# A change to a kernel

A Trainium2 kernel in raw Bass. Each change is traced through the code before it is run; then its result is given, and at the end why.

## The inputs

From the reference program:

~~~python
kernel_name = 'mk_hybrid_d1_jaxref_r8_bd9ab5'
~~~

The reference program's inputs, by name, type and shape:

~~~text
L0_attn_a_x: float32 [4, 1024, 256]
L0_attn_a_lora_start_indices: int32 [4]
L0_attn_a_Wq: float32 [256, 256]
L0_attn_a_Aq: float32 [4, 16, 256]
L0_attn_a_Bq: float32 [4, 256, 16]
L0_attn_a_Wk: float32 [256, 256]
L0_attn_a_Ak: float32 [4, 16, 256]
L0_attn_a_Bk: float32 [4, 256, 16]
L0_attn_a_Wv: float32 [256, 256]
L0_attn_a_Av: float32 [4, 16, 256]
L0_attn_a_Bv: float32 [4, 256, 16]
L0_attn_a_Wo: float32 [256, 256]
L0_attn_a_Ao: float32 [4, 16, 256]
L0_attn_a_Bo: float32 [4, 256, 16]
L0_attn_b_w_in: float32 [256, 1288]
L0_attn_b_conv_w: float32 [768, 4]
L0_attn_b_conv_b: float32 [768]
L0_attn_b_dt_bias: float32 [8]
L0_attn_b_A_log: float32 [8]
L0_attn_b_D: float32 [8]
L0_attn_b_norm_w: float32 [512]
L0_attn_b_w_out: float32 [512, 256]
L0_ffn_Wr: float32 [256, 4]
L0_ffn_br: float32 [4]
L0_ffn_Wg: float32 [4, 256, 1024]
L0_ffn_Wu: float32 [4, 256, 1024]
L0_ffn_Wd: float32 [4, 1024, 256]
~~~

## The kernel

This version passes the check below. Parts that the changes do not touch are left out, as marked.

~~~python
from contextlib import ExitStack
import numpy as np
import concourse.bass as bass
from concourse import mybir
F32 = mybir.dt.float32
F32R = mybir.dt.float32r
BF16 = mybir.dt.bfloat16
I32 = mybir.dt.int32
U32 = mybir.dt.uint32
ALU = mybir.AluOpType
ACT = mybir.ActivationFunctionType
AX = mybir.AxisListType.X
P = 128
BATCH, SEQ, D = 4, 1024, 256
DT = D // P
T = SEQ // P
NT = BATCH * T
HEADS, DH = 16, 16
GROUP = 4
GROUPS = HEADS // GROUP
ADAPTERS, RANK = 4, 16
EXPERTS, FF = 4, 1024
SLOTS = NT + EXPERTS - 1
# ... lines 24 to 28 left out
class Semaphores:
    def __init__(self, nc, ctx):
        self.nc, self.ctx, self.held = nc, ctx, {}
    def __call__(self, name):
        if name not in self.held:
            self.held[name] = self.ctx.enter_context(self.nc.semaphore(name))
# ... lines 35 to 42 left out
class Steps:
    def __init__(self, eng, sem, base=0):
        self.eng, self.sem, self.base, self.n = eng, sem, base, 0
    def __call__(self, ins, wait=True):
        ins.then_inc(self.sem, 1)
        self.n += 1
        if wait:
            self.eng.wait_ge(self.sem, self.base + self.n)
def row_stats(nc, step, tiles, stats, mean_var, var_eps, done):
    for t, x in enumerate(tiles):
# ... lines 53 to 59 left out
def attention(nc, X, C, A):
    HALF = T // 2
    UNITS = BATCH * GROUPS
    BUFS = 5
    RING = 7
    BANKS = 4
# ... lines 66 to 71 left out
    NC = len(CHUNKS)
    TOTAL = 2 * UNITS * NC
# ... lines 74 to 81 left out
    def issued_after(N):
        return CUTS[N + 1]
# ... lines 84 to 87 left out
    def cut(at):
        whole = int(at)
        return min(TOTAL, 2 * NC * whole + sum(x <= at - whole for x in chunk_at) // 2 * 2)
    CUTS = [cut(1 + LEAD)] + [cut(1 + U + LEAD + core_at[n]) for U in range(UNITS) for n in range(CORE)]
    def max_piece_after(p):
        N = next(N for N in range(-1, UNITS * CORE) if issued_after(N) >= (p + 1) * NC)
        return N + 2
    MAX_AT = {}
    for p in range(2, 2 * UNITS):
        MAX_AT.setdefault(max_piece_after(p), []).append(p)
    LORA_AT, XT_AT, OUT_AT, QK_AT, V_AT, LORA_O_AT = (1, 4, 9), (6, 7, 12, 13), (15, 17, 19, 21), (3, 5, 7, 9), (3, 5, 7, 9), 13
    def pieces_after(U, n):
        b, s = U // GROUPS, U % GROUPS
        found = [("max", p) for p in MAX_AT.get(U * CORE + n, [])]
        if s == 0 and b + 1 < BATCH and n in LORA_AT:
            found.append(("lora", b + 1, LORA_AT.index(n)))
        if s == 0 and b + 1 < BATCH and n in XT_AT:
            found.append(("xt", b + 1, XT_AT.index(n)))
        if s == 0 and b >= 1 and n in OUT_AT:
            found.append(("out", b - 1, OUT_AT.index(n)))
        if s % 2 == 1 and b + 1 < BATCH and n in QK_AT:
            found.append(("qk", 2 * b + 2 + s // 2, QK_AT.index(n)))
        if s == 2 and b + 1 < BATCH and n in V_AT:
            found.append(("v", b + 1, V_AT.index(n)))
# ... lines 112 to 114 left out
    EARLY = ([("lora", 0, m) for m in range(2)] + [("xt", 0, i) for i in range(4)] + [("qk", 0, i) for i in range(4)] +
             [("lora", 0, m) for m in (2, 3)] + [("v", 0, i) for i in range(4)])
    AMID = {9: ("qk", 1, 0), 17: ("qk", 1, 1), 25: ("qk", 1, 2), 29: ("max", 0), 33: ("qk", 1, 3), 55: ("max", 1)}
    LATE = [("out", BATCH - 1, i) for i in range(4)]
    entries = list(EARLY)
    for k in range(CUTS[0]):
        entries.append(("chunk", k))
        if k in AMID:
            entries.append(AMID[k])
    for U in range(UNITS):
        for n in range(CORE):
            N = U * CORE + n
            entries += [("chunk", k) for k in range(issued_after(N - 1), issued_after(N))]
            entries += pieces_after(U, n)
    entries += LATE
    BANK = {e: i % BANKS for i, e in enumerate(entries)}
    BY_DVE = [e for e in entries if e[0] in ("lora", "out")]
    BY_ACT = [e for e in entries if e[0] in ("xt", "qk", "v", "max")]
    PIECES = [e for e in entries if e[0] != "chunk"]
    PIECE_NO = {e: i for i, e in enumerate(PIECES)}
    ACT_NO = {e: i for i, e in enumerate(BY_ACT)}
    DVE_NO = {e: i for i, e in enumerate(BY_DVE)}
    SELECTS = ([(0, m) for m in range(4)] + [(1, m) for m in range(3)] + [(2, m) for m in range(3)] + [(1, 3)] +
               [(3, m) for m in range(3)] + [(2, 3), (3, 3)])
    SELECT_NO = {e: i for i, e in enumerate(SELECTS)}
    BEFORE = {e: entries[i - BANKS] for i, e in enumerate(entries) if i >= BANKS}
    assert len(BANK) == len(entries)
    with ExitStack() as held, ExitStack() as ctx:
        sems = Semaphores(nc, held)
        def sb(name, shape, dt=F32):
            return ctx.enter_context(nc.sbuf_tensor("a_" + name, shape, dt))
        def sem(name):
            return sems("a_" + name)
        ps_e = ctx.enter_context(nc.psum_tensor("a_ps_e", [P, HEAD_BANKS, 512], F32))
        ps_m = ctx.enter_context(nc.psum_tensor("a_ps_m", [P, BANKS, 512], F32))
        ps_a = ctx.enter_context(nc.psum_tensor("a_ps_a", [P, 512], F32))
# ... lines 151 to 159 left out
        a_cat = sb("a_cat", [64, 4, D])
        low_and_less = sb("low_and_less", [P, 4, D])
        a_sel = low_and_less[0:64]
        w_t = sb("w_t", [P, 4, DT, D])
        b_t = sb("b_t", [64, 4, D])
        w_eff = sb("w_eff", [P, DT, 4, D])
# ... lines 166 to 172 left out
        xn = sb("xn", [P, HALF, D])
        x_t = sb("x_t", [P, DT, SEQ])
        raw = sb("raw", [P, 4, 512])
        swapped = sb("swapped", [P, 2, 512])
        high = sb("high", [P, 2, 512])
        low = sb("low", [P, 2, 512])
        q_st = sb("q_st", [P, BUFS, SEQ], F32R)
        k_st = sb("k_st", [P, BUFS, SEQ], F32R)
        vals = sb("vals", [P, 2, T, (HEADS + 1) * 17])
        peak = sb("peak", [P, 2, 2, T, 2])
        less = sb("less", [P, 2, 2 * T])
        less_t = low_and_less[64:64 + 2 * T, 0].rearrange("p (a q) -> p a q", a=2)
        stats = C["stats"]
        scr = [nc.dram_tensor(f"a_scr_{n}", (2, HEADS // 2, 4, DH, SEQ), F32, kind="Internal").ap() for n in "qk"]
        sums_d = nc.dram_tensor("a_sums", (2, 2, 2, GROUP, 512), F32, kind="Internal").ap()
        inverse_d = nc.dram_tensor("a_inverse", (2, 2, 2 * GROUP, 512), F32, kind="Internal").ap()
# ... lines 189 to 196 left out
        swap_in = [sem(f"swap_in{i}") for i in range(4)]
        rotated, high_ready, low_ready = sem("rotated"), sem("high_ready"), sem("low_ready")
        scr_out = [sem(f"scr_out{i}") for i in range(2)]
        pair_in = [C["sems"](f"rows_pair{i}") for i in range(BUFS)]
        rows_in = [C["sems"](f"rows_top{i}") for i in range(BUFS)]
        score_ps, chunk_max, less_ready = sem("score_ps"), sem("chunk_max"), sem("less_ready")
        shifted_ps, exp_done, masked, pv_done, acc_sb = (
            sem(n) for n in ("shifted_ps", "exp_done", "masked", "pv_done", "acc_sb"))
        sums_out = [sem(f"sums_out{c}") for c in range(2)]
        out_in = [sem(f"out_in{c}") for c in range(2)]
        sums_in = [sem(f"sums_in{c}") for c in range(2)]
        inverse_out = [sem(f"inverse_out{c}") for c in range(2)]
        den_in = [sem(f"den_in{c}") for c in range(2)]
# ... lines 210 to 215 stand in the diff
            x = A["x"]
            for m, name in enumerate("qkvo"):
                sp.dma_start(w_nat[:, m], A["W" + name].rearrange("(t p) d -> p t d", p=P)).then_inc(w_in, 16)
            for half in range(2):
                sp.dma_start(X[:, half * HALF:(half + 1) * HALF], x[:, half * HALF:(half + 1) * HALF]
                             ).then_inc(x_in[0], 16)
            for m, name in enumerate("qkvo"):
                for t in range(2):
                    sp.dma_start(b_nat[:, m, t], A["B" + name][:, t * P:(t + 1) * P, :].rearrange("e p r -> p e r")
                                 ).then_inc(b_in, 16)
            sp.wait_ge(scr_ready, 2)
            for n in range(2):
                for par in range(2):
                    for half in range(2):
                        sp.dma_start(scr[n][par, :, 2, :, half * 512:(half + 1) * 512],
                                     high[:, n]).then_inc(scr_filled, 16)
            def swap(blk, i):
                sp.wait_ge(piece_act, ACT_NO["qk", blk, i] + 1)
                if blk >= 1 or i >= 2:
# ... lines 235 to 247 stand in the diff
                sp.dma_start(sums_d[(U // 2) % 2, c, U % 2], acc[16:P:32, c]).then_inc(sums_out[c], 16)
                if b >= 1 and g < 2:
                    sp.wait_ge(piece_ps, PIECE_NO["out", b - 1, 3] + 1)
                for u in range(GROUP):
                    at = 64 * (g % 2) + DH * u
                    sp.dma_start(out_t[at:at + DH, g // 2, c * 512:(c + 1) * 512], acc[32 * u:32 * u + DH, c]
                                 ).then_inc(out_in[c], 16)
            def gather_sums(U, c):
                B = U // 2
                sp.wait_ge(sums_out[c], 16 * (U + 1))
                if B >= 1:
                    sp.wait_ge(inverse_out[c], 16 * B)
                sp.dma_start(sums[:, c], sums_d[B % 2, c].rearrange("a u (k q) -> (a u k) q", q=32)
                             ).then_inc(sums_in[c], 16)
            def store_inverse(B, c):
                sp.wait_ge(inverted, 2 * B + c + 1)
                sp.dma_start(inverse_d[B % 2, c].rearrange("u (k q) -> (u k) q", q=32), sums[:, c]
                             ).then_inc(inverse_out[c], 16)
            def spread_inverse(B, c):
                sp.wait_ge(inverse_out[c], 16 * (B + 1))
                if B >= 1:
                    sp.wait_ge(normed, 2 * B - 1 + c)
                sp.dma_start(den[:, c], inverse_d[B % 2, c].unsqueeze(1).to_broadcast([2 * GROUP, DH, 512])
                             ).then_inc(den_in[c], 16)
# ... lines 272 to 284 stand in the diff
                for n in range(CORE):
                    if U >= 1 and n == 2:
                        collect(U - 1, 1)
                    if U >= 2 and U % 2 == 0 and n == 4:
                        gather_sums(U - 1, 1)
                    if U >= 2 and U % 2 == 0 and n == 8:
                        store_inverse(U // 2 - 1, 1)
                    if U >= 2 and U % 2 == 0 and n == 10:
                        spread_inverse(U // 2 - 1, 1)
# ... lines 294 to 302 stand in the diff
                        gather_sums(U, 0)
                    if n == 18 and U % 2 == 1:
                        store_inverse(U // 2, 0)
                    if n == 20 and U % 2 == 1:
                        spread_inverse(U // 2, 0)
            collect(UNITS - 1, 1)
            gather_sums(UNITS - 1, 1)
            store_inverse(UNITS // 2 - 1, 1)
            spread_inverse(UNITS // 2 - 1, 1)
            sp.wait_ge(normed, UNITS)
        @block.vector
        def _(dve):
            step = Steps(dve, dve_step)
            step(nc.vector.memset(causal[:, 0:512 - P], 0.0))
# ... lines 317 to 334 left out
            def norm(b, t):
# ... lines 336 to 341 left out
                nc.vector.tensor_scalar(xn[:, t % HALF], X[:, b * T + t], mean_var[:, b * T + t, 0:1],
                                        rstd[:, b * T + t:b * T + t + 1], ALU.subtract, ALU.mult).then_inc(xn_ready, 1)
            def merge(b, m):
# ... lines 345 to 348 left out
                nc.vector.tensor_tensor(w_eff[:, :, m, :], w_t[:, m], ps_m[:, BANK[e]].rearrange("p (t o) -> p t o", t=DT),
                                        ALU.add).then_inc(piece_dve, 1)
            def add_out(b, i):
                e = "out", b, i
                dve.wait_ge(piece_ps, PIECE_NO[e] + 1)
                to = X[:, b * T + 2 * i:b * T + 2 * i + 2]
                nc.vector.tensor_tensor(to, to, ps_m[:, BANK[e]].rearrange("p (t d) -> p t d", t=2), ALU.add
                                        ).then_inc(piece_dve, 1)
            def maxima(k0, k1):
                for k in range(k0, k1):
                    p, (i, c, r) = k // NC, CHUNKS[k % NC]
                    bank, w = BANK["chunk", k], width(k)
                    dve.wait_ge(score_ps, k + 1)
                    if c == i // HALF:
                        nc.vector.tensor_tensor_reduce(ps_m[:, bank, 0:w], ps_m[:, bank, 0:w], causal[:, 512 - w:], 1.0,
                                                       MASKED, ALU.add, ALU.max, peak[:, p % 2, r, i, c:c + 1]
                                                       ).then_inc(chunk_max, 1)
                    else:
                        nc.vector.tensor_reduce(peak[:, p % 2, r, i, c:c + 1], ps_m[:, bank, 0:w], AX, ALU.max
                                                ).then_inc(chunk_max, 1)
                    if k % NC == NC - 1:
                        fold(p)
            def fold(p):
                at = peak[:, p % 2]
                dve.wait_ge(chunk_max, (p + 1) * NC)
# ... lines 374 to 376 left out
                nc.vector.tensor_scalar(less[:, p % 2].rearrange("p (r t) -> p r t", r=2), at[:, :, :, 0], -1.0, None,
# ... lines 378 to 381 left out
            def turn_first(i):
                half = slice(i // 2 * 512, i // 2 * 512 + 512)
                dve.wait_ge(swap_in[i], 32)
                nc.vector.tensor_tensor(raw[:, i], raw[:, i], rope[:, 0, half], ALU.mult).then_inc(dve_step, 1)
                step(nc.vector.tensor_tensor(swapped[:, i % 2], swapped[:, i % 2], rope[:, 1, half], ALU.mult),
# ... lines 387 to 389 left out
                nc.vector.tensor_tensor(raw[:, i], raw[:, i], swapped[:, i % 2], ALU.add).then_inc(rotated, 1)
# ... lines 391 to 408 left out
            for U in range(UNITS):
                b, g = U // GROUPS, U % GROUPS
                more = b + 1 < BATCH
                for n in range(CORE):
                    N = U * CORE + n
                    maxima(issued_after(N - 1), issued_after(N))
                    if g == 0 and more and n in LORA_AT:
                        merge(b + 1, LORA_AT.index(n))
                    if g == 2 and b >= 1 and n == LORA_O_AT:
                        merge(b, 3)
                    if g == 0 and b >= 1 and n in OUT_AT:
                        add_out(b - 1, OUT_AT.index(n))
                    if g == 0 and more and n in (2, 3, 8, 10):
                        t = 2 * (2, 3, 8, 10).index(n)
# ... lines 423 to 428 left out
            invert(UNITS // 2 - 1, 1)
# ... lines 430 to 433 left out
        def _(pool):
            nc.gpsimd.memset(high[:, 0], 0.0).then_inc(scr_ready, 1)
            nc.gpsimd.memset(high[:, 1], 1.0).then_inc(scr_ready, 1)
# ... lines 437 to 440 left out
            def select(b, m):
                if b >= 1:
                    pool.wait_ge(piece_ps, PIECE_NO["lora", b - 1, m] + 1)
                nc.gpsimd.tensor_tensor(a_sel[:, m], a_cat[:, m], picked[:, 3, b:b + 1].to_broadcast([64, D]), ALU.mult
                                        ).then_inc(selected, 1)
            def rotate(blk, i, part):
                half = slice(i // 2 * 512, i // 2 * 512 + 512)
                base = (4 * (blk - 1) + i) * 2
                if part == 0:
                    pool.wait_ge(swap_in[i], 32 * (blk + 1))
                    nc.gpsimd.tensor_tensor(raw[:, i], raw[:, i], rope[:, 0, half], ALU.mult).then_inc(pool_step, 1)
                elif part == 1:
                    nc.gpsimd.tensor_tensor(swapped[:, i % 2], swapped[:, i % 2], rope[:, 1, half], ALU.mult
                                            ).then_inc(pool_step, 1)
                else:
                    pool.wait_ge(pool_step, base + 2)
# ... lines 457 to 463 stand in the diff
                    pool.wait_ge(scr_out[k], 96 * (blk + 1))
                if p == 0:
                    pool.wait_ge(scr_filled, 16 * 8)
                if p >= BUFS:
                    pool.wait_ge(shifted_ps, ((p - BUFS) // 2 + 1) * 2 * CORE)
                for n, to in enumerate((q_st, k_st)):
                    pool.dma_start(to[:, p % BUFS, :],
                                   scr[n][blk % 2, 2 * (p % 4):2 * (p % 4) + 2].rearrange("h c d q -> (h c d) q")
                                   ).then_inc(pair_in[p % BUFS], 16)
            def put_rows(p):
                pool.wait_ge(piece_act, ACT_NO["max", p] + 1)
                pool.wait_ge(chunk_max, (p + 1) * NC)
                for r in range(2):
                    pool.dma_start(q_st[64 * r + 32:64 * r + 33, p % BUFS, :],
                                   less_t[r * T:(r + 1) * T, p % 2, :]).then_inc(rows_in[p % BUFS], 16)
# ... lines 479 to 504 left out
            for i in range(4):
                for part in range(3):
                    rotate(1, i, part)
# ... lines 508 to 513 left out
            ROPE_AT = {6: (0, 0), 7: (0, 1), 8: (0, 2), 9: (1, 0), 10: (1, 1), 11: (1, 2), 12: (2, 0), 13: (2, 1),
                       14: (2, 2), 15: (0, 3), 17: (1, 3), 19: (3, 0), 21: (3, 1), 23: (3, 2)}
            for U in range(UNITS):
                b, g = U // GROUPS, U % GROUPS
                more = b + 1 < BATCH
                for n in range(CORE):
                    if DIAG[n // 2]:
                        mask(U, n)
                    if g % 2 == 1 and more and n in ROPE_AT:
                        i, part = ROPE_AT[n]
                        if part < 3:
                            rotate(2 * b + 2 + g // 2, i, part)
                        else:
                            remainder(2 * b + 2 + g // 2, i)
                    if g % 2 == 0 and U >= 2 and (U - 1) // GROUPS + 1 < BATCH and n in (1, 4):
                        remainder((U - 1) // GROUPS * 2 + 2 + (U - 1) % GROUPS // 2, 2 + (1, 4).index(n))
                    if n == 0 and U >= 1 and U + 1 < UNITS:
                        load(2 * (U + 1) + 1)
                    if n == 14 and U + 2 < UNITS:
# ... lines 533 to 543 left out
            scale(UNITS // 2 - 1, 1)
        @block.scalar
        def _(act):
            def evacuate(e):
                act.wait_ge(piece_ps, PIECE_NO[e] + 1)
                what, k, i = e[0], e[1], e[-1]
                bank = ps_m[:, BANK[e]]
                if what == "xt":
                    if k >= 1 and i == 0:
                        act.wait_ge(piece_ps, max(PIECE_NO["qk", 2 * k - 1, 3], PIECE_NO["v", k - 1, 3]) + 1)
                    nc.scalar.copy(x_t[:, i % 2, i // 2 * 512:i // 2 * 512 + 512], bank).then_inc(piece_act, 1)
                elif what == "qk":
                    if k >= 1:
                        act.wait_ge(low_ready, 4 * (k - 1) + i + 1)
                    nc.scalar.copy(raw[:, i], bank).then_inc(piece_act, 1)
                elif what == "v":
                    if k >= 2 and i == 0:
                        act.wait_ge(pv_done, (k - 1) * GROUPS * NS)
                    if k == 0 and i == 0:
                        act.wait_ge(ones_ready, 1)
                    to = vals[:, k % 2, 2 * i:2 * i + 2].rearrange("p t (h c) -> p t h c", c=17)[:, :, 0:HEADS, 0:DH]
                    nc.scalar.copy(to, bank.rearrange("p (t h d) -> p t h d", t=2, h=HEADS)).then_inc(piece_act, 1)
                else:
                    if k >= 2:
                        act.wait_ge(rows_in[(k - 2) % BUFS], 32 * ((k - 2) // BUFS + 1))
                    nc.scalar.copy(less_t[:, k % 2], bank[0:2 * T, 0:P]).then_inc(piece_act, 1)
            def round_high(blk, i):
                act.wait_ge(rotated, 4 * blk + i + 1)
                if blk == 0 and i == 0:
# ... lines 573 to 579 stand in the diff
                    act.wait_ge(sums_out[c], 16 * U)
                    act.wait_ge(out_in[c], 64 * U)
                nc.scalar.copy(acc[:, c], ps_a[:]).then_inc(acc_sb, 1)
            def exponential(U, n):
                N = U * CORE + n
                if N >= RING:
                    act.wait_ge(pv_done, (N - RING) // 2 + 1)
                q0 = begin(n // 2)
                for r in range(2):
                    act.wait_ge(shifted_ps, 2 * N + r + 1)
                    nc.scalar.activation(probs[:, N % RING, r, q0:], ps_e[:, (2 * N + r) % HEAD_BANKS, q0:], ACT.Exp,
                                         scale=DH ** -0.5).then_inc(exp_done, 1)
            act.dma_start(starts_i[:], A["starts"].rearrange("(a n) -> a n", a=1).to_broadcast([64, ADAPTERS])
                          ).then_inc(tables_in, 16)
            for m, name in enumerate("qkvo"):
                act.dma_start(a_cat[:, m], A["A" + name].rearrange("e r d -> (e r) d")).then_inc(tables_in, 16)
            for m in range(4):
                act.wait_ge(wt_ps, m + 1)
                nc.scalar.copy(w_t[:, m], ps_e[:, m % HEAD_BANKS, :].rearrange("p (t d) -> p t d", t=DT)).then_inc(wt_sb, 1)
            act.dma_start(rope[:], A["rope"]).then_inc(rope_in, 16)
            for m in range(4):
                act.wait_ge(wt_ps, 5 + m)
                nc.scalar.copy(b_t[:, m], ps_e[0:64, (4 + m) % HEAD_BANKS, 0:D]).then_inc(wt_sb, 1)
# ... lines 603 to 608 left out
            for k in range(CUTS[0]):
                if k in AMID:
                    evacuate(AMID[k])
                if k in (25, 33, 41, 49):
                    round_high(1, (25, 33, 41, 49).index(k))
            for U in range(UNITS):
                b, g = U // GROUPS, U % GROUPS
                more = b + 1 < BATCH
                for n in range(CORE):
# ... lines 618 to 625 left out
                    if g % 2 == 1 and more and n in (11, 14, 21):
                        round_high(2 * b + 2 + g // 2, (11, 14, 21).index(n))
                    if g % 2 == 0 and U >= 2 and (U - 1) // GROUPS + 1 < BATCH and n == 2:
                        round_high((U - 1) // GROUPS * 2 + 2 + (U - 1) % GROUPS // 2, 3)
            take_sums(UNITS - 1, 1)
        @block.tensor
        def _(pe):
            ident = C["ident"]
            pe.wait_ge(w_in, 16 * 4)
            for m in range(4):
                if m >= HEAD_BANKS:
                    pe.wait_ge(wt_sb, m - HEAD_BANKS + 1)
                for d in range(DT):
                    for o in range(2):
                        last = nc.tensor.transpose(ps_e[:, m % HEAD_BANKS, d * D + o * P:d * D + o * P + P],
# ... lines 641 to 649 left out
            def bank_of(e):
                if e in BEFORE:
                    old = BEFORE[e]
                    if old[0] == "chunk":
                        pe.wait_ge(chunk_max, old[1] + 1)
# ... lines 655 to 658 left out
                return ps_m[:, BANK[e]]
            def low_rank(b, m):
# ... lines 661 to 664 left out
                for d in range(DT):
                    last = nc.tensor.matmul(bank[:, d * D:(d + 1) * D], a_sel[:, m, d * P:(d + 1) * P], b_t[:, m],
                                            start=(d == 0), stop=(d == DT - 1), skip_group_check=True)
                last.then_inc(piece_ps, 1)
            def turn_x(b, i):
                bank = bank_of(("xt", b, i))
                d, half = i % 2, i // 2
                pe.wait_ge(xn_ready, b * T + half * HALF + HALF)
# ... lines 673 to 675 left out
            def project(blk, i):
                bank = bank_of(("qk", blk, i))
                b, k, m, half = blk // 2, blk % 2, i % 2, i // 2
                pe.wait_ge(piece_act, ACT_NO["xt", b, 2 * half + 1] + 1)
                pe.wait_ge(piece_dve, DVE_NO["lora", b, m] + 1)
                for d in range(DT):
                    last = nc.tensor.matmul(bank, w_eff[:, d, m, k * P:(k + 1) * P],
                                            x_t[:, d, half * 512:(half + 1) * 512], start=(d == 0), stop=(d == DT - 1))
                last.then_inc(piece_ps, 1)
            def values(b, i):
# ... lines 686 to 688 left out
                for t in range(2):
                    for d in range(DT):
                        last = nc.tensor.matmul(bank[:, t * D:(t + 1) * D], x_t[:, d, (2 * i + t) * P:(2 * i + t + 1) * P],
                                                w_eff[:, d, 2], start=(d == 0), stop=(d == DT - 1))
                last.then_inc(piece_ps, 1)
            def project_out(b, i):
# ... lines 695 to 697 left out
                for t in range(2):
                    for d in range(DT):
                        last = nc.tensor.matmul(bank[:, t * D:(t + 1) * D],
# ... lines 701 to 703 left out
            def turn_less(p):
                bank = bank_of(("max", p))
                pe.wait_ge(less_ready, p + 1)
                nc.tensor.transpose(bank[0:2 * T, 0:P], less[:, p % 2], ident).then_inc(piece_ps, 1)
# ... lines 708 to 720 left out
            def scores(k):
                p, (i, c, _) = k // NC, CHUNKS[k % NC]
                banks = [bank_of(("chunk", k + r)) for r in range(2)]
                if k % NC == 0:
                    pe.wait_ge(pair_in[p % BUFS], 32 * (p // BUFS + 1))
                w = width(k)
                for r in range(2):
                    nc.tensor.matmul(banks[r][:, 0:w], q_st[rows(r), p % BUFS, i * P:(i + 1) * P],
                                     k_st[rows(r), p % BUFS, 512 * c:512 * c + w], start=True, stop=True
                                     ).then_inc(score_ps, 1)
            def shifted(U, n):
# ... lines 732 to 734 left out
                if n < 2:
                    pe.wait_ge(rows_in[p % BUFS], 32 * (p // BUFS + 1))
                if N >= 1:
                    pe.wait_ge(exp_done, max(2 * N + 2 - HEAD_BANKS, 1))
                for r in range(2):
                    nc.tensor.matmul(ps_e[:, (2 * N + r) % HEAD_BANKS, q0:], k_st[rows(r), p % BUFS, j * P:(j + 1) * P],
                                     q_st[rows(r), p % BUFS, 512 * c + q0:512 * (c + 1)], start=True, stop=True
                                     ).then_inc(shifted_ps, 1)
            def weigh(U, m):
                c, j = STEPS[m]
                b, g = U // GROUPS, U % GROUPS
                pe.wait_ge(exp_done, 2 * (U * CORE + 2 * m + 2))
                pe.wait_ge(masked, 2 * (U * sum(DIAG) + sum(DIAG[:m + 1])))
                if m == 0 and g == 0:
                    pe.wait_ge(piece_act, ACT_NO["v", b, 3] + 1)
                if j == 0 and (U, m) != (0, 0):
                    pe.wait_ge(acc_sb, 2 * U + c)
                q0 = begin(m)
                for u in range(GROUP):
                    h = g * GROUP + u
                    last = nc.tensor.matmul(ps_a[32 * u:32 * u + 32, q0:], vals[:, b % 2, j, 17 * h:17 * h + 32],
# ... lines 756 to 761 stand in the diff
                scores(k)
                if k + 1 in AMID:
                    piece(AMID[k + 1])
            for U in range(UNITS):
                for n in range(CORE):
                    N = U * CORE + n
                    shifted(U, n)
                    for k in range(issued_after(N - 1), issued_after(N), 2):
                        scores(k)
                    for e in pieces_after(U, n):
# ... lines 772 to 777 stand in the diff
                piece(e)
        ctx.close()
        sems.clear("a_")
def routed_ffn(nc, X, C, F, name):
    FT = FF // P
    HALVES = 2
    PER = NT // HALVES
    XE = 4
    MARKS = 3
    with ExitStack() as held, ExitStack() as ctx:
        sems = Semaphores(nc, held)
        def sb(n, shape, dt=F32):
            return ctx.enter_context(nc.sbuf_tensor(name + n, shape, dt))
        def sem(n):
            return sems(name + n)
        ps_g = ctx.enter_context(nc.psum_tensor(name + "ps_g", [P, 2, 512], F32))
        ps_u = ctx.enter_context(nc.psum_tensor(name + "ps_u", [P, 2, 512], F32))
        ps_h = ctx.enter_context(nc.psum_tensor(name + "ps_h", [P, 2, 512], F32))
        ps_x = ctx.enter_context(nc.psum_tensor(name + "ps_x", [P, 512], F32))
        ps_y = ctx.enter_context(nc.psum_tensor(name + "ps_y", [P, 512], F32))
        w_gu = sb("w_gu", [P, EXPERTS, DT, 2, FF])
        w_hi = sb("w_hi", [P, EXPERTS, DT, 2 * FF], F32R)
        w_d = sb("w_d", [P, EXPERTS, FT, D])
        w_r = sb("w_r", [P, DT, 32])
        lanes = sb("lanes", [P, 1 + P])
        b_r = sb("b_r", [P, EXPERTS])
# ... lines 804 to 806 left out
        logits = sb("logits", [P, NT, EXPERTS])
        w_sums = sb("w_sums", [P, EXPERTS])
        shift = sb("shift", [P, NT, EXPERTS])
        best = sb("best", [P, NT])
        expd = sb("expd", [P, NT, EXPERTS])
        top_w = sb("top_w", [P, NT])
        hot = sb("hot", [P, NT, EXPERTS])
        taken = sb("taken", [P, NT])
        hot_b = sb("hot_b", [P, NT, EXPERTS], BF16)
# ... lines 816 to 818 left out
        upto = sb("upto", [P, NT, EXPERTS])
        place = sb("place", [P, NT, EXPERTS])
        over = sb("over", [P, EXPERTS, NT])
        tiles = sb("tiles", [P, EXPERTS])
        first = sb("first", [P, EXPERTS])
# ... lines 824 to 845 left out
        hid_t = flat[:, 0:FF]
        rows = flat[:, FF:FF + 2 * D].rearrange("p (a d) -> p a d", a=2)
        xe = flat[:, free:free + XE * D].rearrange("p (a d) -> p a d", a=XE)
        xe_n = flat[:, free + XE * D:free + (XE + 2) * D].rearrange("p (a d) -> p a d", a=2)
        gate, hid = (flat[:, free + (XE + 2) * D + FF * k:free + (XE + 2) * D + FF * (k + 1)] for k in range(2))
        xe_hi = sb("xe_hi", [P, D], F32R)
        xe_lo = sb("xe_lo", [P, D], F32R)
        warm = sb("warm", [P, 1])
        loaded, saved, cleared, wd_in = (sem(n) for n in ("loaded", "saved", "cleared", "wd_in"))
        w_in = [sem(f"w_in{e}") for e in range(EXPERTS)]
# ... lines 856 to 874 left out
        PIECES = [(e, d) for e in range(EXPERTS) for d in range(DT)]
# ... lines 876 to 878 left out
        block = ctx.enter_context(nc.Block())
        @block.sync
        def _(sp):
            sp.wait_ge(cleared, 1)
            sp.dma_start(w_r[:, :, 0:EXPERTS], F["Wr"].rearrange("(t p) e -> p t e", p=P)).then_inc(loaded, 16)
            sp.dma_start(b_r[:], F["br"].rearrange("(a e) -> a e", a=1).to_broadcast([P, EXPERTS])).then_inc(loaded, 16)
            sp.dma_start(lanes[:], F["lanes"]).then_inc(loaded, 16)
            for e in range(EXPERTS):
                for k, w in enumerate(("Wg", "Wu")):
# ... lines 888 to 892 left out
            for e in range(EXPERTS):
                sp.dma_start(w_d[:, e], F["Wd"][e].rearrange("(t p) d -> p t d", p=P)).then_inc(wd_in, 16)
# ... lines 895 to 901 left out
        def _(dve):
# ... lines 903 to 907 left out
            step(nc.vector.tensor_copy(before_b[:], C["before"]))
# ... lines 909 to 915 left out
            def lower(n):
                e, d = PIECES[n]
                dve.wait_ge(hi_ready, n + 1)
                nc.vector.tensor_tensor(columns(e)[:, d].bitcast(F32R), columns(e)[:, d], w_hi[:, e, d].bitcast(F32),
                                        ALU.subtract).then_inc(lo_ready, 1)
            for b in range(BATCH):
                moments(b)
            def all_experts(v):
                return v.unsqueeze(2).to_broadcast([P, NT, EXPERTS])
            dve.wait_ge(sums_ps, 1)
            nc.vector.tensor_copy(w_sums[:], ps_y[:, 0:EXPERTS]).then_inc(sums_taken, 1)
# ... lines 927 to 929 left out
            per_tile = [P, NT, EXPERTS]
# ... lines 931 to 933 left out
            step(nc.vector.tensor_tensor(shift[:], b_r[:].unsqueeze(1).to_broadcast(per_tile), shift[:], ALU.subtract))
            def scores(h):
                some = slice(h * PER, (h + 1) * PER)
                dve.wait_ge(turned_ps, h + 1)
                step(nc.vector.tensor_tensor(
                    logits[:, some].rearrange("p (u k) e -> p u k e", k=4),
                    (ps_x, ps_y)[h][:].rearrange("p (k u c) -> p u k c", k=4, u=4)[:, :, :, 0:EXPERTS],
                    rstd[:, some].rearrange("p (u k) -> p u k", k=4).unsqueeze(3).to_broadcast([P, 4, 4, EXPERTS]),
# ... lines 942 to 950 left out
            nc.vector.tensor_tensor(logits[:], logits[:], all_experts(best[:]), ALU.subtract).then_inc(shifted, 1)
# ... lines 952 to 954 left out
            for e in range(1, EXPERTS):
# ... lines 956 to 959 left out
            totals = ps_g[:, 1, 0:P].rearrange("p (t e) -> p t e", e=EXPERTS)
            for e in range(EXPERTS):
                step(nc.vector.tensor_tensor_scan(upto[:, :, e], ones[:], totals[:, :, e], 0.0, ALU.mult, ALU.add),
                     wait=e + 1 == EXPERTS)
            step(nc.vector.tensor_tensor(place[:], upto[:], totals, ALU.subtract))
            step(nc.vector.tensor_tensor(place[:], place[:], ps_g[:, 0, 0:P].rearrange("p (t e) -> p t e", e=EXPERTS),
                                         ALU.add))
            step(nc.vector.tensor_tensor(over[:], upto[:, NT - 1, :].unsqueeze(2).to_broadcast([P, EXPERTS, NT]),
                                         C["tile_tokens"].unsqueeze(1).to_broadcast([P, EXPERTS, NT]), ALU.is_gt))
            step(nc.vector.tensor_reduce(tiles[:], over[:], AX, ALU.add))
            step(nc.vector.memset(first[:], 0.0))
            for e in range(1, EXPERTS):
                step(nc.vector.tensor_tensor(first[:, e:e + 1], first[:, e - 1:e], tiles[:, e - 1:e], ALU.add))
            step(nc.vector.tensor_scalar(over[:, :, 0], first[:], float(P), None, ALU.mult))
            step(nc.vector.tensor_tensor(place[:], place[:], over[:, :, 0].unsqueeze(1).to_broadcast([P, NT, EXPERTS]),
# ... lines 975 to 995 left out
            for e in range(2, EXPERTS):
# ... lines 997 to 1005 left out
            def weights():
# ... lines 1007 to 1010 left out
                step(nc.vector.tensor_tensor(part_w[:, 0], top_w[:], part_b[:, 0], ALU.subtract))
                step(nc.vector.tensor_copy(part_b[:, 1], part_w[:, 0]))
                step(nc.vector.tensor_tensor(part_w[:, 1], part_w[:, 0], part_b[:, 1], ALU.subtract))
# ... lines 1014 to 1030 left out
            def center(j):
# ... lines 1032 to 1034 left out
                nc.vector.tensor_scalar(xe_n[:, j % 2], xe[:, j % XE], xe_mv[:, j % 2, 0:1], xe_rs[:, j % 2:j % 2 + 1],
                                        ALU.subtract, ALU.mult).then_inc(xe_normed, 1)
            def take(j):
                dve.wait_ge(xe_ps, j + 1)
                nc.vector.tensor_copy(xe_hi[:], ps_x[:, 0:D]).then_inc(xe_sb, 1)
                dve.wait_ge(xe_sb, j + 1)
                nc.vector.tensor_tensor(xe_lo[:], ps_x[:, 0:D], xe_hi[:].bitcast(F32), ALU.subtract
                                        ).then_inc(xe_split, 1)
            def combine(j):
                dve.wait_ge(up_ps, j + 1)
                dve.wait_ge(gate_sb, j + 1)
                nc.vector.tensor_tensor(hid, gate, ps_u[:].rearrange("p b f -> p (b f)"), ALU.mult
# ... lines 1047 to 1050 left out
            def result(j):
# ... lines 1052 to 1054 left out
                nc.vector.scalar_tensor_tensor(rows[:, j % 2], ps_y[:, 0:D], scale[:, j:j + 1], xe[:, j % XE], ALU.mult,
# ... lines 1056 to 1124 left out
        def _(act):
            def raise_high(n):
                e, d = PIECES[n]
                act.wait_ge(w_in[e], 32)
                nc.scalar.copy(w_hi[:, e, d], columns(e)[:, d]).then_inc(hi_ready, 1)
            def turned(g):
# ... lines 1131 to 1133 left out
                nc.scalar.copy(xn_t[:, :, g % 4], (ps_g, ps_u)[g % 2][:]).then_inc(xt_sb, 1)
            def take_logits(h):
# ... lines 1136 to 1138 left out
                nc.scalar.copy(logits_t, ps_h[:, h]).then_inc(logits_sb, 1)
# ... lines 1140 to 1161 left out
            def hidden(j):
                act.wait_ge(ht_ps, j + 1)
                nc.scalar.copy(hid_t[:, 512:1024], ps_h[:, 1]).then_inc(ht_hi, 1)
# ... lines 1165 to 1168 left out
        def _(pe):
# ... lines 1170 to 1215 left out
            def find(which, to, done):
                for t in range(NT):
                    if which == 0 and t % T == 0:
                        pe.wait_ge(row_ready, t // T + 1)
                    last = nc.tensor.matmul(to[:, 0:MARKS * SLOTS], at_row[:, t],
# ... lines 1221 to 1233 left out
            def up(j, e):
# ... lines 1235 to 1238 left out
                for k, ps, done in ((0, ps_g, gate_ps), (1, ps_u, up_ps)):
                    for c in range(FF // 512):
                        col = k * FF + c * 512
                        high = w_hi[:, bass.ds(e, 1), :, col:col + 512]
                        low = w_gu[:, bass.ds(e, 1), :, k, c * 512:(c + 1) * 512].bitcast(F32R)
                        terms = [(xe_hi, high), (xe_hi, low), (xe_lo, high)]
                        for n, (x, w) in enumerate(terms):
                            if x is xe_lo and col == 0:
# ... lines 1247 to 1252 left out
            def down(j, e):
                pe.wait_ge(ht_lo, j + 1)
                pe.wait_ge(ht_hi, j + 1)
                if j == 0:
                    pe.wait_ge(wd_in, 16 * EXPERTS)
# ... lines 1258 to 1260 left out
                for f in range(FT):
                    last = nc.tensor.matmul(ps_y[:, 0:D], hid_t[:, f * P:(f + 1) * P],
# ... lines 1263 to 1265 left out
            def turn_hidden(j):
                pe.wait_ge(hid_ready, j + 1)
                for f in range(FT):
                    last = nc.tensor.transpose(ps_h[:, f // 4, (f % 4) * P:(f % 4 + 1) * P], hid[:, f * P:(f + 1) * P],
                                               ident)
                last.then_inc(ht_ps, 1)
            def expert_of(j):
                return pe.value_load(owner_i[0:1, j:j + 1], min_val=0, max_val=EXPERTS - 1)
# ... lines 1274 to 1287 left out
def mamba(nc, X, C, M):
# ... lines 1289 to 1294 left out
    with ExitStack() as ctx:
        def sb(n, shape, dt=F32):
            return ctx.enter_context(nc.sbuf_tensor("m_" + n, shape, dt))
        def sem(n):
            return C["sems"]("m_" + n)
        def ps(n, banks=1):
            return ctx.enter_context(nc.psum_tensor("m_ps_" + n, [P, banks, 512], F32))
        ps_r, ps_t, ps_b, ps_y, ps_o, ps_s, ps_z = ps("r", 2), ps("t"), ps("b"), ps("y"), ps("o"), ps("s"), ps("z")
        w_in = sb("w_in", [P, DT, IN_PROJ])
        w_out = sb("w_out", [P, ZT, D])
# ... lines 1305 to 1315 left out
        xn = sb("xn", [P, T, D])
# ... lines 1317 to 1343 left out
        acs_d = nc.dram_tensor("m_acs_rows", (2, T, MHEADS, P), F32, kind="Internal").ap()
# ... lines 1345 to 1360 left out
        block = ctx.enter_context(nc.Block())
# ... lines 1362 to 1365 left out
        def _(sp):
            sp.dma_start(w_in[:], M["w_in"].rearrange("(t p) e -> p t e", p=P)).then_inc(loaded, 16)
            sp.dma_start(w_out[:], M["w_out"].rearrange("(t p) d -> p t d", p=P)).then_inc(loaded, 16)
            with nc.allow_non_contiguous_dma(reason="a few hundred words of parameters"):
# ... lines 1370 to 1372 left out
                for k in range(2):
                    sp.dma_start(skip[k * HDIM:(k + 1) * HDIM, :],
                                 M["D"].rearrange("(a t two) -> two a t", a=1, two=2)[k].to_broadcast([HDIM, ZT])
# ... lines 1376 to 1401 left out
        def _(dve):
# ... lines 1403 to 1407 left out
            def norm(b, t):
# ... lines 1409 to 1412 left out
                nc.vector.tensor_scalar(xn[:, t], X[:, N], mean_var[:, N, 0:1], rstd[:, N:N + 1], ALU.subtract, ALU.mult
# ... lines 1414 to 1439 left out
            def more_sizes(b):
# ... lines 1441 to 1444 left out
                step(nc.vector.tensor_tensor(r, e, r, ALU.subtract))
# ... lines 1446 to 1452 left out
            def sums(b):
# ... lines 1454 to 1461 left out
                nc.vector.tensor_tensor(acs[:, 1], two[:, 1], acs[:, 0], ALU.subtract).then_inc(sums_ready, 1)
# ... lines 1463 to 1500 left out
            def last(N):
# ... lines 1502 to 1504 left out
                nc.vector.scalar_tensor_tensor(X[:, N], ps_z[:, 0, 0:D], rms[:], X[:, N], ALU.mult, ALU.add
# ... lines 1506 to 1539 left out
        def _(pool):
            pool.wait_ge(stats_ready, 1)
            inverse_root(nc, rstd[:], var_eps[:], C).then_inc(rstd_ready, 1)
            def keep(b, t):
                N = b * T + t
                pool.wait_ge(xn_ready, N + 1)
                nc.gpsimd.tensor_tensor(X[:, N], X[:, N], xn[:, t], ALU.add).then_inc(xn_added, 1)
# ... lines 1547 to 1566 left out
            for t in range(T):
                keep(0, t)
            for b in range(BATCH):
# ... lines 1570 to 1576 left out
                for t in range(T):
# ... lines 1578 to 1582 left out
                    if b + 1 < BATCH:
                        keep(b + 1, t)
            root(NT - 1)
        @block.scalar
        def _(act):
            def turned_x(b, i):
# ... lines 1589 to 1592 left out
                nc.scalar.copy(xn_t[:, i % 2, i // 2 * 512:i // 2 * 512 + 512], ps_r[:, 1]).then_inc(xt_sb, 1)
# ... lines 1594 to 1599 left out
            def channels(b, n):
                c = ORDER[n]
                for k, bank in enumerate((ps_y, ps_o)):
# ... lines 1603 to 1606 left out
                    nc.scalar.copy(pre[:, n % 2, 3 + 512 * k:3 + 512 * (k + 1)], bank[:, 0])
# ... lines 1608 to 1631 left out
            def keys(b, t):
# ... lines 1633 to 1636 left out
                nc.scalar.copy(b_tok[:], ps_b[:, 0, P:2 * P]).then_inc(b_ready, 1)
# ... lines 1638 to 1643 left out
            def turned(N):
# ... lines 1645 to 1647 left out
                nc.scalar.copy(y_t[:], ps_r[:, 0]).then_inc(yt_sb, 1)
# ... lines 1649 to 1654 left out
            for b in range(BATCH):
# ... lines 1656 to 1675 left out
                for t in range(T):
# ... lines 1677 to 1682 left out
                    if b + 1 < BATCH and t in XT_AT:
                        turned_x(b + 1, XT_AT.index(t))
# ... lines 1685 to 1689 left out
        def _(pe):
            ident = C["ident"]
            def turn_x(b, i):
                d, half = i % 2, i // 2
                pe.wait_ge(xn_ready, b * T + (half + 1) * HALF)
                if i >= 1:
                    pe.wait_ge(xt_sb, 4 * b + i)
                for t in range(HALF):
                    one = nc.tensor.transpose(ps_r[:, 1, t * P:(t + 1) * P], xn[:, half * HALF + t, d * P:(d + 1) * P],
# ... lines 1699 to 1709 left out
            def channels(b, n):
                c = ORDER[n]
                for k, bank in enumerate((ps_y, ps_o)):
# ... lines 1713 to 1789 left out
            def output(N):
# ... lines 1791 to 1793 left out
                for k in range(ZT):
                    one = nc.tensor.matmul(ps_z[:, 0, 0:D], y_t[:, k * P:(k + 1) * P], w_out[:, k], start=(k == 0),
# ... lines 1796 to 1801 left out
            for b in range(BATCH):
# ... lines 1803 to 1818 left out
                for t in range(T):
# ... lines 1820 to 1833 left out
                    if b + 1 < BATCH and t in XT_AT:
                        turn_x(b + 1, XT_AT.index(t))
# ... lines 1836 to 1844 left out
    rope = np.stack([np.repeat(cos, 2, 1), np.stack([-sin, sin], -1).reshape(SEQ, DH)], 0).astype(np.float32)
    rope = np.ascontiguousarray(np.tile(rope.transpose(2, 0, 1), (P // DH, 1, 1)))
    neg = np.stack([np.where(i[None, :] > i[:, None], MASKED, 0.0), np.where(i[None, :] < i[:, None], MASKED, 0.0)], 1)
    table = np.zeros((P, CONSTS), np.float32)
    table[:, 0:P] = np.eye(P)
    table[:, P:3 * P] = neg.reshape(P, 2 * P)
    table[:, 3 * P:4 * P] = (i[:, None] < i[None, :])
    table[:, 4 * P:5 * P] = (i[:, None] <= i[None, :])
    table[:, 5 * P] = i // RANK
    table[:, 5 * P + 1:5 * P + 1 + SLOTS] = np.arange(SLOTS)
    table[:, 5 * P + 1 + SLOTS:5 * P + 1 + SLOTS + NT] = P * np.arange(NT)
    table[:, CONSTS - 1] = -0.5
    lanes = np.concatenate([i[:, None], np.tile(i[None, :], (P, 1))], 1).astype(np.float32)
    return {"const_table": table, "const_rope": rope, "const_lanes": lanes}
# ... lines 1859 to 1867 stand in the diff
            "upto": table[:, 4 * P:5 * P],
            "minus_half": table[:, CONSTS - 1:CONSTS],
            "adapter": table[:, 5 * P:5 * P + 1],
            "slot_no": table[:, 5 * P + 1:5 * P + 1 + SLOTS],
            "tile_tokens": table[:, 5 * P + 1 + SLOTS:CONSTS - 1],
# ... lines 1873 to 1878 stand in the diff
            def _(sp):
                sp.dma_start(table[:], I["const_table"]).then_inc(begun, 16)
                sp.wait_ge(begun, 16)
        for phase in phases:
            phase(nc, X, C, I, out)
# ... lines 1884 to 1889 stand in the diff
    def phase(nc, X, C, I, out):
        F = {k: I["L0_ffn_" + k] for k in ("Wr", "br", "Wg", "Wu", "Wd")}
        F["lanes"] = I["const_lanes"]
        F["x_rows"] = nc.dram_tensor(which + "x_rows", (NT * P, D), F32, kind="Internal").ap()
        F["turn"] = ("g1_", "g2_").index(which)
        F["y_rows"] = (nc.dram_tensor(which + "y_rows", (NT * P, D), F32, kind="Internal").ap() if F["turn"] == 0
                       else out.rearrange("b s d -> (b s) d"))
        routed_ffn(nc, X, C, F, which)
    return phase
def phase_mamba(nc, X, C, I, out):
    mamba(nc, X, C, {k: I["L0_attn_b_" + k]
                     for k in ("w_in", "conv_w", "conv_b", "dt_bias", "A_log", "D", "norm_w", "w_out")})
PHASES = [phase_attention, phase_ffn("g1_"), phase_mamba, phase_ffn("g2_")]
def kernel(**inputs):
# ... lines 1904 to 1907 left out
    I = {k: nc.dram_tensor(k, a.shape, mybir.dt.from_np(a.dtype), kind="ExternalInput").ap()
         for k, a in arrays.items()}
    out = nc.dram_tensor("out", (BATCH, SEQ, D), F32, kind="ExternalOutput").ap()
    program(nc, I, out, PHASES)
    return run_bass_kernel_spmd(nc, [arrays], core_ids=[0]).results[0]["out"]
~~~

## The check

Each version is built for the chip and then run in the instruction-level simulator with its race detector on. The run must end, and the outputs must be finite and agree with the reference within bounds. A version can fail by a data race, a semaphore race, a deadlock, NaN or inf, wrong values, a read of memory that it has not written, or a refusal by the build. The simulator fills memory that was never written with NaN and refuses most reads of bytes that still belong to an earlier tile. The race detector takes semaphore waits and drains, with what follows from them, as order. Queue order serves between TensorE's matmuls and transposes, except in the row-tile case below; on another engine it does not order a compute instruction's write after an earlier compute instruction's read, whatever the distance. It also counts as data races, when nothing orders them, two engines on one PSUM bank and 32-partition quadrant, reads included; two matmuls from different row tiles of one tiling mode into one bank and quadrant; and two Pool instructions in which different Q7 cores both read or both write the same 16 partitions, the cores being counted from each operand's start partition. A wait on an engine's compute instruction covers its earlier compute instructions. Most reads of SBUF or PSUM bytes last written under another tensor's name are refused, padding included.

## Change 1, to the kernel above

~~~diff
--- before.py
+++ after.py
@@ -210,6 +210,16 @@
         inverted, normed = sem("inverted"), sem("normed")
         def rows(r):
             return slice(64 * r, 64 * r + 64)
+        def parts(blk, i):
+            return high[:, i % 2], low[:, i % 2]
+        def keep(eng, blk, i):
+            eng.wait_ge(low_ready, 4 * blk + i + 1)
+            n, half = i % 2, i // 2
+            to = scr[n][blk % 2, :, :, :, half * 512:(half + 1) * 512]
+            hi, lo = parts(blk, i)
+            for c, part in enumerate(((hi, hi, None, lo), (hi, lo, None, hi))[n]):
+                if part is not None:
+                    eng.dma_start(to[:, c], part).then_inc(scr_out[i % 2], 16)
         block = ctx.enter_context(nc.Block())
         @block.sync
         def _(sp):
@@ -235,13 +245,6 @@
                     sp.wait_ge(rotated, 4 * blk + i - 1)
                 for odd in range(2):
                     sp.dma_start(swapped[1 - odd:P:2, i % 2], raw[odd:P:2, i]).then_inc(swap_in[i], 16)
-            def keep(blk, i):
-                sp.wait_ge(low_ready, 4 * blk + i + 1)
-                n, half = i % 2, i // 2
-                to = scr[n][blk % 2, :, :, :, half * 512:(half + 1) * 512]
-                for c, part in enumerate(((high, high, None, low), (high, low, None, high))[n]):
-                    if part is not None:
-                        sp.dma_start(to[:, c], part[:, i % 2]).then_inc(scr_out[i % 2], 16)
             def collect(U, c):
                 sp.wait_ge(acc_sb, 2 * U + c + 1)
                 b, g = U // GROUPS, U % GROUPS
@@ -272,13 +275,13 @@
             for i in range(4):
                 swap(0, i)
             for i in range(4):
-                keep(0, i)
+                keep(sp, 0, i)
             for b in range(1, BATCH):
                 sp.dma_start(X[:, b * T:(b + 1) * T], x[:, b * T:(b + 1) * T]).then_inc(x_in[b], 16)
             for i in range(4):
                 swap(1, i)
             for i in range(4):
-                keep(1, i)
+                keep(sp, 1, i)
             for U in range(UNITS):
                 b, g = U // GROUPS, U % GROUPS
                 more = b + 1 < BATCH
@@ -294,9 +297,9 @@
                     if g % 2 == 1 and more and n in (4, 6, 8, 11):
                         swap(2 * b + 2 + g // 2, (4, 6, 8, 11).index(n))
                     if g % 2 == 1 and more and n in (17, 19):
-                        keep(2 * b + 2 + g // 2, (17, 19).index(n))
+                        keep(sp, 2 * b + 2 + g // 2, (17, 19).index(n))
                     if g % 2 == 0 and U >= 2 and (U - 1) // GROUPS + 1 < BATCH and n in (3, 6):
-                        keep((U - 1) // GROUPS * 2 + 2 + (U - 1) % GROUPS // 2, 2 + (3, 6).index(n))
+                        keep(sp, (U - 1) // GROUPS * 2 + 2 + (U - 1) % GROUPS // 2, 2 + (3, 6).index(n))
                     if n == (22 if g == 0 else 11):
                         collect(U, 0)
                     if n == 13 and U % 2 == 1:
@@ -457,7 +460,8 @@
                     nc.gpsimd.tensor_tensor(raw[:, i], raw[:, i], swapped[:, i % 2], ALU.add).then_inc(rotated, 1)
             def remainder(blk, i):
                 pool.wait_ge(high_ready, 4 * blk + i + 1)
-                nc.gpsimd.tensor_tensor(low[:, i % 2], raw[:, i], high[:, i % 2], ALU.subtract).then_inc(low_ready, 1)
+                hi, lo = parts(blk, i)
+                nc.gpsimd.tensor_tensor(lo, raw[:, i], hi, ALU.subtract).then_inc(low_ready, 1)
             def load(p):
                 blk = p // 4
                 for k in range(2):
@@ -573,7 +577,7 @@
                     act.wait_ge(scr_filled, 16 * 8)
                 if blk >= 1 or i >= 2:
                     act.wait_ge(scr_out[i % 2], 48 * (2 * blk + i // 2))
-                nc.scalar.copy(high[:, i % 2].bitcast(F32R), raw[:, i]).then_inc(high_ready, 1)
+                nc.scalar.copy(parts(blk, i)[0].bitcast(F32R), raw[:, i]).then_inc(high_ready, 1)
             def take_sums(U, c):
                 act.wait_ge(pv_done, U * NS + (FIRST_HALF, SECOND_HALF)[c])
                 if U >= 1:
@@ -756,6 +760,12 @@
                                             probs[:, (U * CORE + 2 * m + u // 2) % RING, u % 2, q0:], start=(j == 0),
                                             stop=(j == HALF * (c + 1) - 1), tile_position=(0, 32 * u))
                 last.then_inc(pv_done, 1)
+            last_bank = BANK["chunk", TOTAL - 1]
+            assert all(BANK[e] != last_bank for e in entries[entries.index(("chunk", TOTAL - 1)) + 1:-len(LATE)])
+            def keep_warm():
+                pe.wait_ge(chunk_max, TOTAL)
+                nc.tensor.matmul(ps_m[:, last_bank], q_st[:, (2 * UNITS - 1) % BUFS, 0:P],
+                                 k_st[:, (2 * UNITS - 1) % BUFS, 0:512], start=True, stop=True)
             for e in EARLY:
                 piece(e)
             for k in range(0, CUTS[0], 2):
@@ -772,6 +782,8 @@
                         piece(e)
                     if n % 2 == 0 and N >= 4:
                         weigh((N - 4) // CORE, (N - 4) % CORE // 2)
+                    if issued_after(N - 2) == TOTAL:
+                        keep_warm()
             for m in (NS - 2, NS - 1):
                 weigh(UNITS - 1, m)
             for e in LATE:
@@ -1859,9 +1871,12 @@
 CONSTS = 5 * P + 1 + SLOTS + NT + 1
 def program(nc, I, out, phases):
     with ExitStack() as ctx:
+        with ExitStack() as under:
+            hid = [under.enter_context(nc.sbuf_tensor("hidden_" + k, [P, FF], F32R)) for k in ("high", "less")]
         X = ctx.enter_context(nc.sbuf_tensor("x_res", [P, NT, D], F32))
         table = ctx.enter_context(nc.sbuf_tensor("table", [P, CONSTS], F32))
         C = {
+            "hid": hid,
             "ident": table[:, 0:P],
             "neg": table[:, P:3 * P].rearrange("p (a k) -> p a k", a=2),
             "before": table[:, 3 * P:4 * P],
@@ -1873,6 +1888,7 @@
         }
         C["stats"] = ctx.enter_context(nc.sbuf_tensor("row_statistics", [P, NT, 6], F32))
         C["sems"] = Semaphores(nc, ctx)
+        C["wd_rows"] = nc.dram_tensor("down_rows", (EXPERTS * P, 2 * FF // P * D), F32, kind="Internal").ap()
         C["begun"] = begun = ctx.enter_context(nc.semaphore("begun"))
         with nc.Block() as block:
             @block.sync
@@ -1884,6 +1900,7 @@
 def phase_attention(nc, X, C, I, out):
     A = {k: I["L0_attn_a_" + k] for k in ("Wq", "Wk", "Wv", "Wo", "Aq", "Ak", "Av", "Ao", "Bq", "Bk", "Bv", "Bo")}
     A["x"] = I["L0_attn_a_x"].rearrange("b (t p) d -> p (b t) d", p=P)
+    A["Wd"] = I["L0_ffn_Wd"]
     A["starts"], A["rope"] = I["L0_attn_a_lora_start_indices"], I["const_rope"]
     attention(nc, X, C, A)
 def phase_ffn(which):
~~~

### Trace

1. Hunks in order.
 - `parts` and `keep(eng, blk, i)` are added at attention scope. They touch `high`, `low`, `scr`, `low_ready` and `scr_out`.
 - The old SP-local `keep` is removed.
 - Four `keep` calls now pass `sp`.
 - Pool's `remainder` takes `hi, lo` from `parts`.
 - ACT's `round_high` writes `parts(blk, i)[0]`.
 - PE gains `last_bank`, an assert, and `keep_warm()`. That function reads `q_st`, `k_st` and writes one `ps_m` bank.
 - The unit loop calls `keep_warm` when `issued_after(N - 2) == TOTAL`.
 - `program` allocates and frees two `hidden_` SBUF tensors before `X`, and stores them in `C["hid"]`.
 - The DRAM tensor `down_rows` is added.
 - `A["Wd"]` is added.

2. Does the moved `keep` alter any transfer? `parts` returns `high[:, i % 2], low[:, i % 2]`. The old code indexed `part[:, i % 2]` at the DMA. For i=0 (n=0) the tuple `(hi, hi, None, lo)` gives components 0, 1, 3 from high, high, low. For i=3 (n=1, half=1) `(hi, lo, None, hi)` gives high, low, high. These are the same three DMAs of 16 on `scr_out[i % 2]`, so `48 * (2 * blk + i // 2)` in `round_high` still counts right. Every call passes `sp`, so the queue is the same too. The names `low_ready`, `scr_out` and `scr` are bound before the block. This closes with identical instructions.

3. `remainder` subtracts `hi` from `raw[:, i]` into `lo`, with the same operands as the removed line. `round_high` bitcasts the same slice to F32R. Nothing moves here.

4. `hid` allocation: `under` closes before `x_res` is allocated, so the bytes are reused. Does any printed line write or read `C["hid"]`, `A["Wd"]` or `C["wd_rows"]`? None does, so no bytes come to be last written under the `hidden_` names by a printed line. Space during the short life is 2 × 1024 × 4 = 8 KiB per partition, freed before anything else. This is harmless on the printed lines.

5. `keep_warm`, PSUM side. It writes `ps_m[:, last_bank]`, the bank of chunk TOTAL-1. Does an engine still read that bank? `pe.wait_ge(chunk_max, TOTAL)` follows DVE's reduction of the last chunk. The assert says that no entry after that chunk, except LATE, uses this bank. Earlier users of the bank were released by `bank_of` for that chunk. The LATE `out` pieces come later on PE, and their `piece_ps` increment stands behind the warm matmuls in issue order. The output is 512 fp32 columns, one bank, so the shape is legal. No PSUM conflict is found.

6. `keep_warm`, deadlock. All TOTAL chunks have been issued by N-2, DVE's `maxima` for them needs only `score_ps`, and those matmuls are ahead on PE. The wait can be met.

7. `keep_warm`, SBUF side. UNITS = BATCH*GROUPS = 4*4 = 16, so `2 * UNITS - 1` = 31, and 31 % BUFS = 31 % 5 = 1. The stationary operand is `q_st[:, 1, 0:128]`, all 128 partitions. The moving operand is `k_st[:, 1, 0:512]`, all 128 partitions. Who fills slot 1 for piece 31? `load(31)` does: two heads × 4 components × 16 = 128 partitions, awaited by PE in `scores` through `pair_in[1]`. So the bytes are written under their own name, and the base data has landed.

8. Who else writes slot 1? `put_rows(31)` does: `pool.dma_start(q_st[64 * r + 32:64 * r + 33, p % BUFS, :], ...)`, that is partitions 32 and 96 of slot 1, all 1024 columns, so columns 0 to 127 are included. The warm matmul reads partitions 32 and 96 at columns 0:128. The question is whether something orders the two.

9. What `put_rows(31)` waits for: `piece_act` at `ACT_NO["max", 31] + 1`, and `chunk_max` at 32*NC = TOTAL. The second wait protects the score matmuls, which read those rows earlier, because DVE's reduction follows them. The warm matmul itself carries no increment, and `put_rows` waits on nothing that comes after it.

10. Where the pieces fall on PE. Let N0 be the first N with `issued_after(N) >= TOTAL`. `max_piece_after(31)` returns N0 + 2. The call condition `issued_after(N - 2) == TOTAL` first holds at N = N0 + 2. In that iteration the order on PE is `shifted`, any scores (none), `pieces_after` with `("max", 31)` and so `turn_less(31)`, perhaps `weigh`, then `keep_warm`. So the transpose that releases `put_rows(31)` is issued just before the first warm matmul.
 - After `turn_less(31)` increments `piece_ps`, ACT copies `less_t`, `piece_act` rises, and Pool starts the two DMAs.
 - PE meanwhile goes to `keep_warm`, whose wait `chunk_max >= TOTAL` was already needed for `less_ready` at 32, so it does not delay.

11. Does PE wait for `rows_in` of piece 31 before the first `keep_warm`? The wait is in `shifted`: `if n < 2: pe.wait_ge(rows_in[p % BUFS], 32 * (p // BUFS + 1))`. The line setting p is left out, but `weigh` takes heads u//2 from step 2m + u//2, so the two pairs of a unit alternate with n and piece 31 is first needed in U = 15 with n below 2. That wait cannot come before `turn_less(31)` on PE, since the rows it waits for depend on that transpose; otherwise the passing kernel would hang. At iteration N0 + 2, `shifted` precedes the piece, so the wait for piece 31 lies in a later iteration. The warm matmul of N0 + 2 thus lies between `turn_less(31)` and that wait.

12. Finding: on the printed lines nothing keeps the first `keep_warm`'s read of partitions 32 and 96 of `q_st` slot 1 apart from `put_rows(31)`, which writes them by DMA. No printed semaphore wait leads from the matmul to the DMA, and none from the DMA's `rows_in` to this matmul. The same holds for any further warm matmul before the `shifted` wait. The position of the `put_rows` call is left out, but the missing edge does not depend on it: a later place on Pool still carries no wait on these matmuls. Could the later PE `piece_ps` or `shifted_ps` waits on Pool give it? `load(p)` waits on `shifted_ps` for `(p - BUFS) // 2 + 1` units, which for p=31 is 14 units and so up to U=13. N0 + 2 is at the end of U = 14 or close to it. Those counts are not shown to reach the warm matmul.

13. `k_st` slot 1: `put_rows` as printed writes `q_st` only. Nothing further is found there. The result of the warm matmul is discarded, so no value would differ.

14. Weighing. The `keep` refactor and the new allocations are inert. The warm matmul is sound in PSUM, but reads all 128 partitions of a slot of which two rows are still to be overwritten, ordered by `chunk_max` alone. The forecast is a data race between the TensorE read and the Pool-queue DMA write on `q_st`. It depends on the left-out Pool schedule only if that holds `put_rows(31)` behind a later PE increment.

Verdict before the run: it fails with a data race (chance of passing: 7 in 100).

### Result

The version deadlocked.

~~~text
DeadlockException: Deadlock detected!
simulate(): machine quiescent with 33 timeline(s) still parked — deadlock:
  core 0 I-158: parked on SemWait { wait: SyncWait { sync_type: semaphore, id: 150, ant_name: Some("a_acc_sb"), wait_mode: sem_ge_imm, wait_value: Some(1), wait_reg: None }, receive_overhead_ns: 0 }
  core 0 I-2750: parked on SemWait { wait: SyncWait { sync_type: semaphore, id: 147, ant_name: Some("a_exp_done"), wait_mode: sem_ge_imm, wait_value: Some(4), wait_reg: None }, receive_overhead_ns: 35 }
  core 0 I-3845: parked on SemWait { wait: SyncWait { sync_type: semaphore, id: 146, ant_name: Some("a_shifted_ps"), wait_mode: sem_ge_imm, wait_value: Some(3), wait_reg: None }, receive_overhead_ns: 8 }
[cut]
~~~

## Trying a fix

In the cut message, ACT waits in `exponential(0, 1)` for `a_shifted_ps` 3, SP in `collect(0, 0)` for `a_acc_sb` 1. The `a_exp_done` 4 wait is likely Pool's mask for N = 1. PE has therefore finished only `shifted(0, 0)`. At N = 0, added `if issued_after(N - 2) == TOTAL:` calls `issued_after(-2)`, which reads `CUTS[-1]`, the final cut TOTAL. PE enters `keep_warm()` and awaits all TOTAL maxima, whose scores stand behind it. A guard must exclude the wrapped index. N = 1 reads `CUTS[0]`. Separately, step 12's `q_st` overlap with `put_rows(31)` would surface next. Taking both operands from `k_st`, which `put_rows` as printed leaves alone, removes it without a wait on Pool's left-out schedule.

~~~diff
--- before.py
+++ after.py
@@ -765,5 +765,5 @@
             def keep_warm():
                 pe.wait_ge(chunk_max, TOTAL)
-                nc.tensor.matmul(ps_m[:, last_bank], q_st[:, (2 * UNITS - 1) % BUFS, 0:P],
+                nc.tensor.matmul(ps_m[:, last_bank], k_st[:, (2 * UNITS - 1) % BUFS, 0:P],
                                  k_st[:, (2 * UNITS - 1) % BUFS, 0:512], start=True, stop=True)
             for e in EARLY:
@@ -783,5 +783,5 @@
                     if n % 2 == 0 and N >= 4:
                         weigh((N - 4) // CORE, (N - 4) % CORE // 2)
-                    if issued_after(N - 2) == TOTAL:
+                    if N >= 2 and issued_after(N - 2) == TOTAL:
                         keep_warm()
             for m in (NS - 2, NS - 1):
~~~

With the guard, the first warm matmul comes after all scores, so its `chunk_max` wait can be met. Its reads of `k_st` slot 1 follow PE's `pair_in` wait for piece 31, and no later load uses that slot. Types, shapes, space and semaphore counts stay the same. The remaining risk is a PSUM or SBUF conflict in left-out lines that the early deadlock hid; the bank assert and the later `piece_ps` increments make that unlikely. Chance of passing: 88 in 100.

The patched version passed the check.

The run confirms the two edits together; neither was tested alone, and nothing ran on a chip. The guard cures the hang and adds no wait; the operand swap gives up nothing, as the product is discarded. That the `q_st` overlap "would surface next" is unproven. "All TOTAL maxima, whose scores stand behind it" is too wide: chunks below `CUTS[1]` were issued already, the last of them in the trip N = 0 itself. PE's own parked wait is not in the cut message; its place follows from the printed lines and from `a_shifted_ps` stopping short of 3. Pool's mask was a guess at left-out lines.

## Why change 1 failed

A semaphore wait can be met only if neither the work that raises the count nor anything that this work depends on stands behind it in the waiting engine's own queue. The rule comes from the code. Before the change, the printed wait on maxima in `bank_of` named an entry of `BEFORE`, `BANKS` places earlier in `entries`, so its scores were already issued.

A chip would hang too: the Trainium skill's page on debugging hangs lists an unsatisfiable set of semaphore waits as a cause.

The trace in hindsight. The forecast was right that the version fails and wrong about the kind of failure. Step 6 claimed that "All TOTAL chunks have been issued by N-2", and step 10 that the call condition "first holds at N = N0 + 2". Both assumed that `N - 2` is a real earlier step. The first trip was never worked: `CUTS` begins with `cut(1 + LEAD)` for argument -1, so no entry exists for -2. Putting N = 0 into that line would have shown the wait on PE before its own scores.

The race of steps 8 to 12 is a separate matter, and no run showed it, because the deadlock came first. That no printed wait orders `put_rows(31)` after the warm matmul is a sound reading, and the race is likely. Step 12's "the missing edge does not depend on it" is too strong, though: the place of `put_rows(31)` on Pool is left out, and a left-out wait ahead of it there, such as one on `exp_done` for a later `shifted`, could put a warm matmul before the DMA. The patched version does not have it, since its warm matmul no longer reads `q_st`.

To carry over. When a new guard looks up a schedule list at an index shifted backwards, put in the first trips: in Python a negative index reads the end of the list, and a wait guarded by it can be placed ahead of the work it needs.
